# Three-way bf16 split of the layer-0 products moved from GpSimd to TensorE and ScalarE, with a third PSUM bank and new semaphores

A Trainium2 kernel in raw Bass, reviewed for correctness before it was run.

## The reference

~~~python
import numpy as np
import jax
import jax.numpy as jnp
def _softmax(x, axis=-1):
    return jax.nn.softmax(x, axis=axis)
def _gelu(x):
    return jax.nn.gelu(x, approximate=True)
def _silu(x):
    return jax.nn.silu(x)
def _sigmoid(x):
    return jax.nn.sigmoid(x)
def _layernorm(x, axis=-1, eps=1e-05):
    m = jnp.mean(x, axis=axis, keepdims=True)
    v = jnp.var(x, axis=axis, keepdims=True)
    return (x - m) / jnp.sqrt(v + eps)
def _scatter_add(tgt, idx, src, axis=0):
    return tgt.at[idx].add(src)
def _segment_sum(src, seg, n):
    return jax.ops.segment_sum(src, seg, n)
kernel_name = 'mk_gnn_resnorm_d2_gnn_r8_ed14ac'
def setup_inputs(seed: int=0):
    np.random.seed(seed)
    _w = jnp.asarray
    def _rec_inputs():
        import jax
        import jax.numpy as jnp
        _gk = jax.random.key(seed)
        x = -0.0003713 + 1 * jax.random.normal(jax.random.fold_in(_gk, 1), (6250, 256), jnp.float32)
        _s = jax.random.randint(jax.random.fold_in(_gk, 2), (50000,), 0, 6250, jnp.int32)
        _d = jax.random.randint(jax.random.fold_in(_gk, 3), (50000,), 0, 6250, jnp.int32)
        _loop = jnp.arange(6250, dtype=jnp.int32)
        src = jnp.concatenate([_s, _d, _loop])
        dst = jnp.concatenate([_d, _s, _loop])
        _o = jnp.argsort(dst, stable=True)
        src = src[_o]
        dst = dst[_o]
        edge_type_8 = jax.random.randint(jax.random.fold_in(_gk, 12), (106250,), 0, 8, jnp.int32)
        return (x, src, dst, edge_type_8)
    x, src, dst, edge_type_8 = _rec_inputs()
    def _L0_gnn_setup():
        import jax, jax.numpy as jnp
        import numpy as np
        N_NODES = 6250
        N_EDGES = 100000
        D_IN = 256
        D_OUT = 256
        key = jax.random.key(seed)
        k1, k2, k3, k4 = jax.random.split(key, 4)
        bound = 1.0 / np.sqrt(D_IN)
        vertex_features = jax.random.normal(k1, (N_NODES, D_IN), dtype=jnp.float32)
        edge_index = jax.random.randint(k2, (2, N_EDGES), 0, N_NODES, dtype=jnp.int32)
        w0 = jax.random.uniform(k3, (D_IN, D_OUT), minval=-bound, maxval=bound, dtype=jnp.float32)
        w1 = jax.random.uniform(k4, (D_IN, D_OUT), minval=-bound, maxval=bound, dtype=jnp.float32)
        return {'vertex_features': vertex_features, 'edge_index': edge_index, 'w0': w0, 'w1': w1}
    _L0_gnn_all = _L0_gnn_setup()
    _L0_gnn_in = {k: v for k, v in _L0_gnn_all.items() if k in ('w0', 'w1')}
    del _L0_gnn_all
    def _L1_gnn_setup():
        import jax, jax.numpy as jnp
        import numpy as np
        N, E, R, H, D = (3750, 37500, 8, 8, 32)
        IN_F = 256
        NEG_SLOPE = 0.2
        key = jax.random.key(seed)
        k = jax.random.split(key, 6)
        x = jax.random.normal(k[0], (N, IN_F), dtype=jnp.float32)
        W = jax.random.normal(k[1], (R, H * D, IN_F), dtype=jnp.float32) * 0.05
        attn_src = jax.random.normal(k[2], (H, D), dtype=jnp.float32) * 0.1
        attn_dst = jax.random.normal(k[3], (H, D), dtype=jnp.float32) * 0.1
        edge_index = jax.random.randint(k[4], (2, E), 0, N, dtype=jnp.int64) if jax.config.read('jax_enable_x64') else jax.random.randint(k[4], (2, E), 0, N, dtype=jnp.int32)
        edge_type = jax.random.randint(k[5], (E,), 0, R, dtype=edge_index.dtype)
        return dict(x=x, W=W, attn_src=attn_src, attn_dst=attn_dst, edge_index=edge_index, edge_type=edge_type)
    _L1_gnn_all = _L1_gnn_setup()
    _L1_gnn_in = {k: v for k, v in _L1_gnn_all.items() if k in ('W', 'attn_src', 'attn_dst')}
    del _L1_gnn_all
    return {'x': x, 'src': src, 'dst': dst, 'edge_type_8': edge_type_8, 'L0_gnn_w0': _L0_gnn_in['w0'], 'L0_gnn_w1': _L0_gnn_in['w1'], 'L1_gnn_W': _L1_gnn_in['W'], 'L1_gnn_attn_src': _L1_gnn_in['attn_src'], 'L1_gnn_attn_dst': _L1_gnn_in['attn_dst']}
def reference(x, src, dst, edge_type_8, L0_gnn_w0, L0_gnn_w1, L1_gnn_W, L1_gnn_attn_src, L1_gnn_attn_dst):
    import jax
    import jax.numpy as jnp
    def _L0_gnn_ref(vertex_features, edge_index, w0, w1):
        import jax, jax.numpy as jnp
        import numpy as np
        N_NODES = 6250
        N_EDGES = 100000
        D_IN = 256
        D_OUT = 256
        w0_features = vertex_features @ w0
        w1_features = vertex_features @ w1
        dst, src = (edge_index[0], edge_index[1])
        messages = w1_features[src]
        neighbours = jax.ops.segment_sum(messages, dst, num_segments=vertex_features.shape[0])
        return jax.nn.relu(w0_features + neighbours)
    def _L1_gnn_ref(x, W, attn_src, attn_dst, edge_index, edge_type):
        import jax, jax.numpy as jnp
        import numpy as np
        N, E, R, H, D = (3750, 37500, 8, 8, 32)
        IN_F = 256
        NEG_SLOPE = 0.2
        n = x.shape[0]
        r = W.shape[0]
        h, d = attn_src.shape
        h_all = jnp.einsum('nf,rof->rno', x, W).reshape(r, n, h, d)
        src, dst = (edge_index[0], edge_index[1])
        h_src = h_all[edge_type, src]
        h_dst = h_all[edge_type, dst]
        scores = jnp.einsum('ehd,hd->eh', h_src, attn_src) + jnp.einsum('ehd,hd->eh', h_dst, attn_dst)
        scores = jnp.where(scores > 0, scores, NEG_SLOPE * scores)
        amax = jnp.maximum(jax.ops.segment_max(scores, dst, num_segments=n), 0.0)
        w = jnp.exp(scores - amax[dst])
        denom = jax.ops.segment_sum(w, dst, num_segments=n) + 1e-12
        w = w / denom[dst]
        msg = h_src * w[..., None]
        out = jax.ops.segment_sum(msg, dst, num_segments=n)
        return out.reshape(n, h * d)
    edge_index = jnp.stack([src, dst])
    x = _layernorm(x + _L0_gnn_ref(x, edge_index, L0_gnn_w0, L0_gnn_w1), axis=-1)
    x = _layernorm(x + _L1_gnn_ref(x, L1_gnn_W, L1_gnn_attn_src, L1_gnn_attn_dst, edge_index, edge_type_8), axis=-1)
    return x
_drawn_inputs = setup_inputs
def setup_inputs(seed=0):
    import zlib
    import numpy as np
    out = dict(_drawn_inputs(seed))
    spreads = {}
    factors = {}
    for name, (base, spread) in spreads.items():
        noise = np.random.default_rng([zlib.crc32(name.encode()), seed]).standard_normal(out[name].shape)
        drawn = base * np.exp(spread * noise) if base else spread * noise
        out[name] = jnp.asarray(drawn.astype(out[name].dtype))
    for name, factor in factors.items():
        out[name] = (out[name] * factor).astype(out[name].dtype)
    return out
~~~

## The kernel before

This version passed the check below.

Parts that the change does not touch are left out, as marked.

~~~python
from contextlib import ExitStack
import concourse.bass as bass
from concourse import mybir
P = 128
F32 = mybir.dt.float32
BF16 = mybir.dt.bfloat16
F16 = mybir.dt.float16
I32 = mybir.dt.int32
ALU = mybir.AluOpType
ACT = mybir.ActivationFunctionType
X = mybir.AxisListType.X
BIG = 1.0e30
NO_NODE = 8191.0
LN_EPS = 1e-5
DEN_EPS = 1e-12
SLOPE = 0.2
def graph_layers(nc, x, xT, src, dst, etype, w0, w1, W, WT, attn_src, attn_dst, out):
    N, D = x.shape
    E = src.shape[0]
    R = W.shape[0]
    H, HD = attn_src.shape
    DC = D // P
    NT = -(-N // P) + 1
    NT += NT % 2
    NP_ = NT * P
    ET = -(-E // P)
    TAIL = E - (ET - 1) * P
    B = P // H
    NB = -(-(ET + NT - 2) // B)
    STEPS = B * NB
    BLK = -(-STEPS // P)
    KP = BLK * P
    FULL = (ET - 1) // P
    REST = (ET - 1) - FULL * P
    RH = R * H
    AW = D + H
    KW = 2 * P + 2
    SLOTS = B + 1
    assert D == H * HD and B * H == P
    BK = NT // 2
    SPAN = 2 * P
    KR = BLK * P
    FULLR = E // KR
    PP = 2
    TBG = PP * BLK
    TB = 2 * TBG
    NBT = -(-(-(-E // KR)) // (2 * PP))
    NG2 = 2 * NBT
    HC = P // 4
    WW = (TBG * P + BK * (2 * HC - 2)) // HC
    NPAIR = -(-BK // 2)
    HIGH = 4096
    SIDES = P // HC
    COLS = -(-((E + BK * (P - 1)) // P) // 8) * 8
    NG = COLS // 4
    RING = 5
    SEL = 3
    OH = COLS // 2
    MASKED = 9
    EARLY = 6
    GOES_AT, Q_AT = 33, 36
    JUMPS_AT = 8
    YW = 3 * D // 2
    assert WW <= P and COLS <= KR and OH <= 512 and E <= P * KR and NP_ * 512 < 2 ** 24
    assert WW * HC < HIGH and HIGH * HIGH <= 2 ** 24 and KR < HIGH and NPAIR <= 16
    assert OH % 4 == 0 and OH <= 512 and NT - 1 - Q_AT <= NBT // 2 and 2 * NBT * PP <= P
    def dram(name, shape, dt):
        return nc.dram_tensor(name, shape, dt, kind="Internal").ap()
    edge_rows_d = dram("edge_rows_d", [KP, 4 * P], F32)
    step_tile_d = dram("step_tile_d", [KP], I32)
    y_d = dram("y_d", [NP_, YW], F32)
# ... lines 72 to 79 left out
    with ExitStack() as ctx:
        def sb(name, shape, dt):
            return ctx.enter_context(nc.sbuf_tensor(name, shape, dt))
        def sem(name):
            return ctx.enter_context(nc.semaphore(name))
        nodes = sb("nodes", [P, NT * AW], F32)
        RW = 25888
        region = sb("region", [P, RW], F32)
        ZW = 4864 + NT * RH
        edge_z = sb("edge_z", [P, ZW], F32)
        type_t = sb("type_t", [P, KP], F32)
        local_t = sb("local_t", [P, KP], F32)
        idx_t = sb("idx_t", [P, KP], I32)
        ident = sb("ident", [P, P], F32)
        iota_row = sb("iota_row", [P, P], F32)
        iota_n = sb("iota_n", [P, SPAN], F32)
        pick = sb("pick", [P, H * SLOTS], F32)
        ones = sb("ones", [P, 1], F32)
        part = sb("part", [P, 1], F32)
        minus_half = sb("minus_half", [P, 2], F32)
        iota8 = sb("iota8", [P, R], F32)
        tile_row = sb("tile_row", [1, KP], I32)
        bucket_row = sb("bucket_row", [1, KR], I32)
        wab = sb("wab", [P, DC, 2 * RH], F32)
        job_row = sb("job_row", [1, 32], I32)
        ps = ctx.enter_context(nc.psum_tensor("ps", [P, 8, 512], F32))
        def view(base, at, *shape):
            n = 1
# ... lines 108 to 144 left out
        GA = o
# ... lines 146 to 176 left out
        win = [view16(region, GA, TB, WW)] + [view16(region, GA + TB * WW // 2 * n, TB // 2, WW, 2) for n in range(1, 4)]
        at = [view16(region, GA + 2 * TB * WW + TB * HC * n, 2, TB // 2, HC, 2) for n in range(3)]
        iota_h = view16(region, RW - COLS - COLS // 2, COLS)
        assert GA + 2 * TB * WW + 3 * TB * HC + KR <= RW - COLS - COLS // 2
        o = 0
        y_idx = view(edge_z, o, COLS).bitcast(I32); o += COLS
        y_local = view(edge_z, o, COLS); o += COLS
        w01 = view(edge_z, o, DC, 2 * D); o += 2 * DC * D
        x_t = [view(edge_z, o + 2 * DC * P * n, DC, 2 * P) for n in range(2)]; o += 4 * DC * P
        y_two = [view(edge_z, o + 2 * D * n, 2, D) for n in range(2)]; o += 4 * D
        misc = view(nodes, NT * D, NT * H)
        assert o <= 4864
        w_i, p_i = pair_i, bit_i
        v_col = view(region, GA + 2 * TB * WW + 3 * TB * HC, KR).bitcast(I32)
        sums0 = view(nodes, 0, NT * D)
        o = 0
        step_f = view(region, o, BLK, 4 * P)
        rows_i = view(region, o, 3, BLK, P).bitcast(I32); o += 3 * BLK * P
        firsts = view(region, o, KP); o += KP
# ... lines 196 to 289 left out
        rden = view(region, o, NT, H); o += NT * H
        res = [view(region, o + 2 * D * h, 2, D) for h in range(8)]; o += 16 * D
        fin = [view(region, o + D * h, D) for h in range(8)]; o += 8 * D
        minus_mean = [view(region, o + 2 * h, 2) for h in range(4)]; o += 8
        shift = [view(region, o + 2 * h, 2) for h in range(4)]; o += 8
        moments_at = [view(region, o + 4 * h, 2, 2) for h in range(4)]; o += 16
        veps_at = [view(region, o + 2 * h, 2) for h in range(4)]; o += 8
        rstd_at = [view(region, o + 2 * h, 2) for h in range(4)]; o += 8
        names = """pads_set edges_in acol_in w_in iotas setup sort_ps sort_in y_ps y_done y_kept bt_made masked counted v_made
            goes_made y_split scans summed wp_made split_made grids_made at_made at_filled win_v win_a moved halves_made s_near s_made
            o_ps y_ready segs0 sel0_near sel0_made added0 pool_turns rows_stored firsts_made step_rows steps_stored
            tables_ps tables_out local_out lasts_io near_kept firsts_io kl_kept links_io links_made wT_in relu_made
            stats_made stats_seen aggr_made veps_made rstd_made xn_made xt_ps xts_made unit_made unit_copied h_stored jobs_made
            begun mask_made st_near st_made b_made prod_made bsel_made z_made zl_made turned sloped run_made
            hm_made lev_ps lev_in swept picked_made fore_made drop_made carry_kept peaked shifted factors fm_made fm_ps
            scaled exps w_turned w_ready aparts sel_made acc_zero msgs segs added den_made rden_made res_made sum_made
            x2_ps fin_made""".split()
        (pads_set, edges_in, acol_in, w_in, iotas, setup, sort_ps, sort_in, y_ps, y_done, y_kept, bt_made, masked,
         counted, v_made, goes_made, y_split, scans, summed, wp_made, split_made, grids_made, at_made, at_filled, win_v, win_a, moved,
         halves_made, s_near, s_made, o_ps, y_ready, segs0, sel0_near, sel0_made, added0, pool_turns, rows_stored,
         firsts_made, step_rows, steps_stored, tables_ps, tables_out, local_out, lasts_io, near_kept, firsts_io,
         kl_kept, links_io, links_made, wT_in, relu_made, stats_made, stats_seen, aggr_made, veps_made, rstd_made,
         xn_made, xt_ps, xts_made, unit_made, unit_copied, h_stored, jobs_made, begun, mask_made, st_near, st_made,
         b_made, prod_made, bsel_made, z_made, zl_made, turned, sloped, run_made, hm_made, lev_ps, lev_in, swept,
         picked_made, fore_made, drop_made, carry_kept, peaked, shifted, factors, fm_made, fm_ps, scaled, exps,
         w_turned, w_ready, aparts, sel_made, acc_zero, msgs, segs, added, den_made, rden_made, res_made, sum_made,
         x2_ps, fin_made) = [sem(n) for n in names]
        xt_in = [sem(f"xt_in{h}") for h in range(2)]
# ... lines 318 to 328 left out
        ITN = NT // 2
        assert NT % 2 == 0
        SU = {}
        PS = {"counts": 1, "v": 2, "goes": 3, "q": 4, "bucket": 5, "wab": 6}
        IN = {"v": 2, "goes": 3, "q": 5, "w_f": 6, "bucket": 8, "cells": 8, "wab": 11}
# ... lines 334 to 339 left out
        def is_batch(b):
            return not isinstance(b, int) or 0 <= b < NB
        def in_batches(body):
            for i in range(-2, NB + 2):
                body(i)
        def on_scalar(k):
            return k % 4 == 0
        def y_tile_at(k):
            return Q_AT + k // 2 + 1 if k % 2 and Q_AT + k // 2 + 1 < NT else None
        def window_ready(eng, k):
            if on_scalar(k):
                eng.wait_ge(win_a, k // 4 + 1)
            else:
                eng.wait_ge(win_v, k - k // 4)
        AT = {"pads": 0, "wab": 1, "rows": 3, "firsts": 4, "tiles": 5, "gather": 19, "local": 22, "turn": 22, "edges": 26,
              "borders": 31, "whole": 36, "links": 43}
        USED = (E + BK * (P - 1)) // P
        NU = 10 * (BK - 1) + 6
        def done_at(t):
# ... lines 359 to 361 left out
        LATE = 25
        INVERSE = 11
# ... lines 364 to 371 left out
        def _(v):
            n = [0]
            def do(ins):
                n[0] += 1
                ins.then_inc(setup, 1)
                v.wait_ge(setup, n[0])
            v.memset(src_i, (2 * NPAIR + 2) * SPAN).then_inc(pads_set, 1)
            v.memset(dst_i, 0).then_inc(pads_set, 1)
            v.memset(minus_half[:, :], -0.5).then_inc(pads_set, 1)
            v.wait_ge(iotas, 2)
            do(v.tensor_copy(iota_row[:, :], it_i[:, 0:P]))
            do(v.tensor_copy(iota_h, it_i[:, 0:COLS]))
            do(v.tensor_copy(iota_n[:, :], it_i[:, 0:SPAN]))
            do(v.tensor_copy(part[:, :], pt_i))
            do(v.tensor_copy(iota8[:, :], it_i[:, 0:R]))
            do(v.tensor_scalar(four_i, it_i[:, 0:P], PP // 2, PP // 2, ALU.logical_shift_right, ALU.logical_shift_left))
            SU["iotas"] = n[0]
            do(v.tensor_scalar(ident[:, :], iota_row[:, :], part[:, 0:1], None, ALU.is_equal))
            do(v.memset(ones[:, :], 1.0))
            do(v.memset(center, HIGH * 1.5 - 0.5))
            do(v.memset(minus_one, -1.0))
            do(v.memset(start, 0.0))
            do(v.tensor_scalar(midway, iota_row[:, 0:NPAIR], 2.0, 0.75, ALU.mult, ALU.add))
            SU["midway"] = n[0]
            do(v.tensor_scalar(earlier, iota_row[:, :], part[:, 0:1], None, ALU.is_gt))
            do(v.tensor_copy(batch_first, four_i))
            do(v.tensor_scalar(batch_past, batch_first, float(PP), part[:, 0:1], ALU.add, ALU.is_gt))
            do(v.tensor_scalar(batch_first, batch_first, part[:, 0:1], None, ALU.is_gt))
# ... lines 400 to 414 left out
            v.wait_ge(masked, MASKED)
            v.wait_ge(counted, NPAIR - MASKED)
            do(v.tensor_copy(cnt_i[:, 0, :], cnt_all))
            do(v.tensor_scalar(cnt_i[:, 1, :], cnt_i[:, 0, :], 12, None, ALU.logical_shift_right))
            do(v.tensor_scalar(cnt_i[:, 0, :], cnt_i[:, 0, :], HIGH - 1, None, ALU.bitwise_and))
            v.tensor_copy(cnt, cnt_i.rearrange("p b t -> p t b")).then_inc(counted, 1)
            do(v.tensor_scalar(loc_i, src_i, SPAN - 1, None, ALU.bitwise_and))
            do(v.scalar_tensor_tensor(out=v_row, in0=dst_i, scalar=512.0, in1=loc_i, op0=ALU.mult, op1=ALU.add))
            do(v.tensor_scalar(inside, bt, float(BK), None, ALU.is_lt))
            v.scalar_tensor_tensor(out=v_row, in0=v_row, scalar=1.0, in1=inside, op0=ALU.add,
                                   op1=ALU.mult).then_inc(v_made, 1)
            v.wait_ge(v_made, 1)
            v.wait_ge(acol_in, 32)
            do(v.memset(blk, 0.0))
# ... lines 429 to 662 left out
            def link_rows():
                NBX = KP // B
# ... lines 665 to 964 left out
            def residual_stats(it):
# ... lines 966 to 968 left out
                else:
                    v.wait_ge(x2_ps, it // 2 + 1)
                v.wait_ge(aggr_made, 2 * (ITN + it))
                for h in range(2):
                    v.bn_stats(stats[h][:, :], res[it % 8][:, h, :] if par else ps[:, it // 2 % 4, h * D:(h + 1) * D]).then_inc(stats_made, 1)
                if it >= 4:
                    v.wait_ge(rstd_made, INVERSE * BK + 4 * (it - 4) + 4)
                for h in range(2):
                    v.wait_ge(stats_made, 2 * (ITN + it) + h + 1)
                    v.sem_inc(stats_seen, 1)
                    v.bn_aggr(moments_at[it % 4][:, h, :], stats[h][:, :]).then_inc(aggr_made, 1)
# ... lines 980 to 988 left out
        def _(sp):
            for a, w in enumerate((w1, w0)):
                sp.dma_start(w01[:, :, a * D:(a + 1) * D], w.rearrange("(c p) n -> p c n", p=P)).then_inc(w_in, 16)
            def load_chunk(it):
                if it >= 2:
                    sp.wait_ge(y_ps, 2 * (it - 1))
                some = min(2 * P, N - 2 * it * P)
                sp.dma_start(x_t[it % 2][:, :, 0:some], xT[:, 2 * it * P:2 * it * P + some]
                             .rearrange("(c p) n -> p c n", p=P)).then_inc(xt_in[it % 2], 16)
            load_chunk(0)
            sp.wait_ge(pads_set, 2)
# ... lines 1000 to 1007 left out
            for a, att in enumerate((attn_src, attn_dst)):
                sp.dma_start(acol[:, a, :], att.rearrange("h d -> (h d)").rearrange("(c p) -> p c", p=P),
                             allow_slow_non_contiguous=True).then_inc(acol_in, 16)
            for it in range(ITN):
                if it == 3:
                    sp.dma_start(w_first, W[0:R - 2].rearrange("r (c p) f -> p r c f", p=P)).then_inc(w_in, 16)
                    for n in range(2):
                        sp.dma_start(w_last[n], W[R - 2 + n].rearrange("(c p) f -> p c f", p=P)).then_inc(w_in, 16)
                if it + 2 < ITN:
                    load_chunk(it + 2)
                sp.wait_ge(y_split, 3 * it + 3)
                sp.dma_start(y_d[2 * it * P:2 * it * P + 2 * P, :].rearrange("(t p) n -> p t n", p=P),
                             y_words[it % 2]).then_inc(y_stored[it % 2], 16)
            sp.wait_ge(pads_set, 6)
            for a, arr in enumerate((dst, src, etype)):
                sp.dma_start(rows_i[:, a, 0:FULL, :],
                             arr[0:FULL * P * P].rearrange("(b p e) -> p b e", p=P, e=P)).then_inc(edges_in, 16)
                sp.dma_start(rows_i[0:REST, a, FULL, :],
                             arr[FULL * P * P:(ET - 1) * P].rearrange("(p e) -> p e", e=P)).then_inc(edges_in, 16)
                sp.dma_start(rows_i[REST:REST + 1, a, FULL, 0:TAIL],
# ... lines 1028 to 1033 left out
            def store_rows():
                sp.wait_ge(setup, SU["rows"])
                sp.dma_start(edge_rows_d.rearrange("(b p) n -> p b n", p=P), rows_f).then_inc(rows_stored, 16)
            def store_step_tiles():
                sp.wait_ge(setup, SU["tiles"])
                sp.dma_start(step_tile_d.rearrange("(b p) -> p b", p=P), j_i[:, 0:BLK],
                             allow_slow_non_contiguous=True).then_inc(steps_stored, 16)
                sp.wait_ge(steps_stored, 16)
                sp.dma_start(tile_row[:, :], step_tile_d.rearrange("(a k) -> a k", a=1)).then_inc(steps_stored, 16)
            def last_edges():
                sp.wait_ge(setup, SU["lasts"])
                sp.dma_start(last_d[0:1].rearrange("(a n) -> a n", a=1), dm[0:1, 0, 0:1]).then_inc(lasts_io, 16)
                sp.dma_start(last_d[1:1 + KP].rearrange("(b p) -> p b", p=P), dm[:, :, P],
                             allow_slow_non_contiguous=True).then_inc(lasts_io, 16)
                sp.wait_ge(lasts_io, 32)
                sp.dma_start(dm[:, :, 0], last_d[0:KP].rearrange("(b p) -> p b", p=P),
                             allow_slow_non_contiguous=True).then_inc(lasts_io, 16)
                sp.wait_ge(setup, SU["near"])
                sp.dma_start(near_d.rearrange("(b p e) -> p b e", p=P, e=P), near_bf).then_inc(near_kept, 16)
            def first_steps():
                sp.wait_ge(setup, SU["firsts_kept"])
                sp.dma_start(first_d[KP:KP + 1].rearrange("(a n) -> a n", a=1), dm[0:1, 0, 0:1]).then_inc(firsts_io, 16)
                sp.dma_start(first_d[0:KP].rearrange("(b p) -> p b", p=P), kl_rows[:, :, 0],
                             allow_slow_non_contiguous=True).then_inc(firsts_io, 16)
                sp.wait_ge(firsts_io, 32)
                sp.dma_start(kl_rows[:, :, P], first_d[1:KP + 1].rearrange("(b p) -> p b", p=P),
                             allow_slow_non_contiguous=True).then_inc(firsts_io, 16)
            def store_links():
                sp.wait_ge(setup, SU["kl"])
                for n, col in enumerate((KW - 1, P + 1)):
                    sp.dma_start(whole_d[n, :].rearrange("(b p) -> p b", p=P), kl_rows[:, :, col],
# ... lines 1065 to 1149 left out
            for it in range(ITN - 7, ITN - 1):
                store_out(it)
            sp.wait_ge(fin_made, NT - 1)
            sp.dma_start(out[(NT - 2) * P:N, :], fin[2 * ((ITN - 1) % 4)][0:N - (NT - 2) * P, :]).then_inc(stored[(ITN - 1) % 4], 16)
            for n in range(4):
                sp.wait_ge(stored[n], 32 * ((ITN + 2 - n) // 4) + (16 if n == (ITN - 1) % 4 else 0))
        @block.gpsimd
        def _(g):
# ... lines 1158 to 1161 left out
            def gather_columns(c):
                if c >= RING:
                    g.wait_ge(segs0, 4 * (c - RING) + 4)
                for u in range(4):
                    k = 4 * c + u
                    g.indirect_dma_start(rows0[c % RING][:, u, :], None, y_d,
                                         bass.IndirectOffsetOnAxis(ap=y_idx[:, k:k + 1], axis=0),
                                         bounds_check=node_bound, oob_is_err=True).then_inc(gath0[c % RING], 16)
            def gather_step_rows():
                g.wait_ge(setup, SU["tiles"])
                g.wait_ge(rows_stored, 16)
                for b in range(BLK):
                    g.indirect_dma_start(step_f[:, b, :], None, edge_rows_d,
                                         bass.IndirectOffsetOnAxis(ap=i_i[:, b:b + 1], axis=0),
                                         bounds_check=KP - 1, oob_is_err=True).then_inc(step_rows, 16)
            def split(it):
                y, parts = y_two[it % 2], y_parts[it % 2]
                g.wait_ge(y_kept, 4 * it + 4)
                g.tensor_tensor(y, y, parts[:, :, 0, :], ALU.subtract).then_inc(y_split, 1)
                g.wait_ge(y_split, 3 * it + 1)
                g.tensor_copy(parts[:, :, 1, :], y).then_inc(y_split, 1)
                g.wait_ge(y_split, 3 * it + 2)
                g.tensor_tensor(parts[:, :, 2, :], y, parts[:, :, 1, :], ALU.subtract).then_inc(y_split, 1)
            for it in range(ITN):
                if it == JUMPS_AT:
                    g.wait_ge(goes_made, 1)
                    g.tensor_tensor(jumps, jumps, wd[:, 1, :].unsqueeze(1).to_broadcast([P, WW, BK]),
                                    ALU.mult).then_inc(goes_made, 1)
                split(it)
            for h in range(2):
                g.wait_ge(y_stored[h], 16 * ((ITN + 1 - h) // 2))
            g.wait_ge(y_ready, 1)
            for c in range(NG + LATE):
                if c < NG:
                    if 4 * c <= OH < 4 * c + 4:
                        g.wait_ge(y_ready, 2)
                    gather_columns(c)
                if c == AT["gather"]:
                    gather_step_rows()
            g.wait_ge(h_stored, 16 * (NT - 1))
            ha_rows = ha_d.rearrange("n (r w) -> (n r) w", w=AW)
            def gather(b, s):
                for q in range(4):
                    g.wait_ge(segs, B * b + 4 * q + 4)
                    g.sem_inc(pool_turns, 1)
                    for u in range(4):
                        k = 4 * q + u
                        g.indirect_dma_start(rows[s][:, k, :], None, ha_rows,
                                             bass.IndirectOffsetOnAxis(ap=idx_t[:, B * b + k:B * b + k + 1], axis=0),
                                             bounds_check=row_bound, oob_is_err=True).then_inc(gath[s][q], 16)
            g.wait_ge(begun, 1)
            for b in range(NB):
                gather(b, b % 4)
            def finish(it):
                n = it % 4
                g.wait_ge(aggr_made, 2 * (ITN + it) + 2)
                if it >= 4:
                    g.wait_ge(fin_made, 2 * it - 6)
# ... lines 1220 to 1222 left out
                g.tensor_tensor(rstd_at[n], veps_at[n], minus_half[:, :], ALU.pow).then_inc(rstd_made, 1)
                g.wait_ge(rstd_made, INVERSE * BK + 4 * it + 3)
                g.tensor_tensor(shift[n], minus_mean[n], rstd_at[n], ALU.mult).then_inc(rstd_made, 1)
            for it in range(ITN):
                finish(it)
        @block.scalar
        def _(a):
            def by_blocks(row):
                return row.rearrange("p (t b) -> p b t", b=BLK)
            def keep_products(tile):
                par, h = tile // 2 % 2, tile % 2
                a.wait_ge(y_ps, tile + 1)
                if tile >= 4 and h == 0:
                    a.wait_ge(y_split, 3 * (tile // 2) - 3)
                    a.wait_ge(y_stored[par], 16 * ((tile // 2 - 2) // 2 + 1))
                a.copy(y_two[par][:, h, :], ps[:, tile % 2, 0:D]).then_inc(y_kept, 1)
                a.copy(y_parts[par][:, h, 0, :], ps[:, tile % 2, 0:D]).then_inc(y_kept, 1)
                a.copy(sums0[:, tile * D:(tile + 1) * D], ps[:, tile % 2, D:2 * D]).then_inc(y_done, 1)
            near_turns = [0]
            keep_products(0)
            a.wait_ge(setup, SU["midway"])
            a.wait_ge(bt_made, 1)
            for t in range(MASKED, NPAIR):
                k = t - MASKED
                if k >= 2:
                    a.wait_ge(counted, k - 1)
                a.activation(far[k % 2], bt, ACT.Abs, bias=midway[:, t:t + 1], scale=-1.0).then_inc(s_near, 1)
                near_turns[0] += 1
                a.wait_ge(s_near, near_turns[0])
                a.activation(masks[t], far[k % 2], ACT.Relu, bias=center, scale=float(2 - 2 * HIGH),
                             accum_out=cnt_all[:, t:t + 1]).then_inc(counted, 1)
                keep_products(k + 1)
            for tile in range(NPAIR - MASKED + 1, EARLY):
# ... lines 1256 to 1260 left out
            for tile in range(EARLY, Q_AT + 1):
                keep_products(tile)
                if tile == GOES_AT:
                    a.wait_ge(sort_ps, PS["goes"])
                    a.copy(goes_i[0:WW, :], ps[0:WW, 7, P:2 * P]).then_inc(sort_in, 1)
            a.copy(grid_p, iota_row[:, 0:HC].unsqueeze(2).to_broadcast([P, HC, 2])).then_inc(grids_made, 1)
            a.copy(grid_w, iota_row[:, 0:WW].unsqueeze(2).to_broadcast([P, WW, 2])).then_inc(grids_made, 1)
            a.wait_ge(sort_ps, PS["q"])
            for n, blocks in enumerate((slice(0, 4), slice(4, BLK))):
                a.activation(by_blocks(q_i)[:, blocks, :],
                             ps[:, 6 + n, 0:(blocks.stop - blocks.start) * P].rearrange("p (b t) -> p b t", t=P),
                             ACT.Relu, bias=minus_one).then_inc(sort_in, 1)
            a.wait_ge(wp_made, 2)
            a.copy(w_f, w_i).then_inc(sort_in, 1)
            a.wait_ge(sort_in, IN["w_f"])
            def windows_of(k, first, end):
                if k >= 4 and first == 0:
                    a.wait_ge(moved, k - 3)
                to = win[k % 4]
                for j in range(first, end):
                    last = a.activation(to[:, j, :], iota_row[:, 0:WW], ACT.Abs, bias=w_f[:, TB * k + j:TB * k + j + 1],
                                        scale=-1.0)
                if end == TB:
                    last.then_inc(s_near, 1)
                    near_turns[0] += 1
                    a.wait_ge(s_near, near_turns[0])
                    a.activation(to, to, ACT.Relu, bias=ones[:, 0:1], scale=-1.0).then_inc(win_a, 1)
            windows_of(0, 0, TB)
            for k in range(NBT):
                ahead = k // 4 * 4 + 4
                if ahead < NBT:
                    windows_of(ahead, TBG // 2 * (k % 4), TBG // 2 * (k % 4) + TBG // 2)
                if y_tile_at(k) is not None:
                    keep_products(y_tile_at(k))
                if k == 2:
                    a.wait_ge(sort_ps, PS["bucket"])
                    a.copy(bucket_row[0:1, 0:512], ps[0:1, 6, :]).then_inc(sort_in, 1)
                    a.copy(bucket_row[0:1, 512:KR], ps[0:1, 7, 0:KR - 512]).then_inc(sort_in, 1)
            a.wait_ge(o_ps, NBT)
            a.wait_ge(y_stored[1], 16 * (ITN // 2))
            for h in range(2):
                a.activation(cells_i[:, h * OH:(h + 1) * OH], ps[:, 4 + h, 0:OH], ACT.Copy, scale=128.0).then_inc(sort_in, 1)
            a.wait_ge(y_ready, 3)
# ... lines 1304 to 1320 left out
            def turned_tables(b):
                a.wait_ge(tables_ps, b + 1)
                cols = slice(b * P, b * P + P)
                a.copy(type_t[:, cols], ps[:, 6, 0:P])
                a.copy(idx_t[:, cols], ps[:, 6, P:2 * P]).then_inc(tables_out, 1)
            a.wait_ge(jobs_made, 1)
            table_regs = [a.alloc_register(f"table_job{k}") for k in range(BK - 1)]
            a.load(table_regs, job_row[0:1, 0:BK - 1])
            jobs = [a.snap(r, min_val=0, max_val=BK - 2) for r in table_regs] + [BK - 1]
            LONE = 2 * min(t for t in range(BK) if unit_at(t, 0) >= NG) - 1
            def copy_nodes(t):
                a.wait_ge(xt_ps, t + 1)
                a.copy(xts[t % 2], ps[:, 7, :].rearrange("p (h c n) -> p h c n", h=2, c=DC)).then_inc(xts_made, 1)
            def copy_unit(t, n, h, q):
                bank = 4 + n % 2
# ... lines 1336 to 1430 left out
            for it in range(ITN):
                normalise(it)
        @block.tensor
        def _(t):
            def turn_rows(row, bank):
                for b in range(BLK):
                    mm = t.transpose(ps[:, bank + b // 4, (b % 4) * P:(b % 4) * P + P], row[:, b * P:b * P + P], ident[:, :])
                return mm
            t.wait_ge(w_in, 32)
            def products(tile):
                it, h = tile // 2, tile % 2
                if h == 0:
                    t.wait_ge(xt_in[it % 2], 16 * (it // 2 + 1))
                if tile >= 2:
                    t.wait_ge(y_done, tile - 1)
                for c in range(DC):
                    mm = t.matmul(ps[:, tile % 2, :], lhsT=x_t[it % 2][:, c, h * P:(h + 1) * P], rhs=w01[:, c, :],
                                  start=(c == 0), stop=(c == DC - 1))
                mm.then_inc(y_ps, 1)
            for tile in range(EARLY):
                products(tile)
            t.wait_ge(counted, NPAIR - MASKED + 1)
            for n, lhsT in enumerate((earlier, batch_first, batch_past, ones[:, 0:1].to_broadcast([P, P]))):
                mm = t.matmul(ps[:, 7, BK * n:BK * n + BK], lhsT=lhsT,
                              rhs=cnt.rearrange("p t b -> p (t b)")[:, 0:BK], start=True, stop=True)
            mm.then_inc(sort_ps, 1)
            t.wait_ge(v_made, 1)
            turn_rows(v_row, 4).then_inc(sort_ps, 1)
            for tile in range(EARLY, Q_AT + 1):
                products(tile)
                if tile == GOES_AT:
                    t.wait_ge(goes_made, 3)
                    t.transpose(ps[0:WW, 7, P:2 * P], goes_row, ident[:, :]).then_inc(sort_ps, 1)
            t.wait_ge(summed, NPAIR + 2)
            t.wait_ge(sort_in, IN["goes"])
            turn_rows(q_row, 6).then_inc(sort_ps, 1)
            def move(k):
                t.wait_ge(at_filled, 2 * k + 2)
                window_ready(t, k)
                if k >= 2:
                    t.wait_ge(halves_made, k - 1)
                else:
                    t.wait_ge(sort_in, IN["v"])
                for j in range(TB):
                    mm = t.matmul(ps[0:WW, 2 + k % 2, j // TBG * 2 * HC:j // TBG * 2 * HC + 2 * HC],
                                  lhsT=win[k % 4][:, j, :] if on_scalar(k) else win[k % 4][:, j // 2, :, j % 2],
                                  rhs=at[k % 3][:, :, j // 2, :, j % 2],
                                  start=(j % TBG == 0), stop=(j % TBG == TBG - 1))
                mm.then_inc(moved, 1)
            def settle(k):
                t.wait_ge(halves_made, k + 1)
                t.wait_ge(s_made, 2 * k + 2)
                for s in range(2):
                    for n in range(2):
                        for h in range(2):
                            mm = t.matmul(ps[:, 4 + h, 0:OH], lhsT=halves[k % 2][0:WW, s, n, :],
                                          rhs=S_c[k % 2][s][0:WW, h * OH:(h + 1) * OH], start=(k == 0 and s == 0 and n == 0),
                                          stop=(k == NBT - 1 and s == 1 and n == 1))
                mm.then_inc(o_ps, 1)
            for k in range(NBT):
                move(k)
                if k:
                    settle(k - 1)
                if y_tile_at(k) is not None:
                    products(y_tile_at(k))
                if k == 1:
                    t.wait_ge(setup, SU["bucket"])
                    t.wait_ge(sort_in, IN["q"])
                    for b in range(BLK):
                        mm = t.matmul(ps[0:1, 6 + b // 4, (b % 4) * P:(b % 4) * P + P], lhsT=b_f[:, b:b + 1], rhs=ident[:, :],
                                      start=True, stop=True)
                    mm.then_inc(sort_ps, 1)
            settle(NBT - 1)
            t.wait_ge(sort_in, IN["bucket"])
            t.wait_ge(y_done, NT)
            def sum_columns(c):
                t.wait_ge(gath0[c % RING], 64 * (c // RING + 1))
                t.wait_ge(sel0_made, c + 1)
                for u in range(4):
                    if c:
                        t.wait_ge(added0, 4 * (c - 1) + u + 1)
                    for h in range(2):
                        for k in range(3):
                            mm = t.matmul(ps[:, u, h * D:(h + 1) * D], lhsT=sel0[c % SEL][:, u, h * P:(h + 1) * P],
                                          rhs=parts0[c % RING][:, u, k, :], start=(k == 0), stop=(k == 2))
                    mm.then_inc(segs0, 1)
            def small_weights():
                t.wait_ge(setup, SU["blk"])
                t.wait_ge(w_in, 16 * 5)
                for fc in range(DC):
                    for r in range(R):
                        for c in range(DC):
                            mm = t.matmul(ps[:, 6, fc * 2 * RH + r * 2 * H:fc * 2 * RH + (r + 1) * 2 * H],
                                          lhsT=w_nat[r][:, c, fc * P:(fc + 1) * P], rhs=blk[:, c, :],
                                          start=(c == 0), stop=(c == DC - 1))
                mm.then_inc(sort_ps, 1)
            def first_edges():
                t.wait_ge(setup, SU["firsts"])
                t.wait_ge(sort_in, IN["wab"])
                for b in range(BLK):
                    mm = t.matmul(ps[:, 6 + b // 4, (b % 4) * P:(b % 4) * P + P], lhsT=cf[:, b:b + 1].to_broadcast([P, P]),
                                  rhs=ident[:, :], start=True, stop=True)
                mm.then_inc(firsts_made, 1)
            def turn_tables(b):
                t.wait_ge(setup, SU["local"])
                if b >= 1:
                    t.wait_ge(tables_out, b)
                    t.wait_ge(local_out, b)
                for n in range(2):
                    t.transpose(ps[:, 6, n * P:n * P + P], step_f[:, b, (n + 2) * P:(n + 3) * P], ident[:, :])
                t.transpose(ps[:, 6, 2 * P:3 * P], step_local[:, b, :], ident[:, :]).then_inc(tables_ps, 1)
            def turn_nodes(job):
                par = job % 2
# ... lines 1544 to 1546 left out
                for h in range(2):
                    for c in range(DC):
                        mm = t.transpose(ps[:, 7, (h * DC + c) * P:(h * DC + c + 1) * P],
                                         xn[par][:, h, c * P:(c + 1) * P], ident[:, :])
                mm.then_inc(xt_ps, 1)
            def table_unit(job, n, h, q):
                par = job % 2
# ... lines 1554 to 1671 left out
def kernel(x, src, dst, edge_type_8, L0_gnn_w0, L0_gnn_w1, L1_gnn_W, L1_gnn_attn_src, L1_gnn_attn_dst):
# ... lines 1673 to 1686 left out
    aps = {k: nc.dram_tensor(k + "_in", a.shape, mybir.dt.from_np(a.dtype), kind="ExternalInput").ap()
           for k, a in arrays.items()}
    out = nc.dram_tensor("out", (n, d), F32, kind="ExternalOutput").ap()
# ... lines 1690 to 1693 left out
~~~

## The change

Each neighbour product `y` is stored as three bf16 parts whose sum carries the fp32 value. The remainders are now formed in PSUM: a matmul of `minus_ident` with the part just stored subtracts it from the bank, and ScalarE copies out the next part. This removes the GpSimd `split` chain and the `y_two` buffers. The early product tiles rotate over banks 0, 1 and 6, so the subtractions of one tile interleave with the products of the next.

~~~diff
--- before.py
+++ after.py
@@ -58,9 +58,8 @@
     OH = COLS // 2
     MASKED = 9
     EARLY = 6
     GOES_AT, Q_AT = 33, 36
-    JUMPS_AT = 8
     YW = 3 * D // 2
     assert WW <= P and COLS <= KR and OH <= 512 and E <= P * KR and NP_ * 512 < 2 ** 24
     assert WW * HC < HIGH and HIGH * HIGH <= 2 ** 24 and KR < HIGH and NPAIR <= 16
     assert OH % 4 == 0 and OH <= 512 and NT - 1 - Q_AT <= NBT // 2 and 2 * NBT * PP <= P
@@ -94,8 +93,9 @@
         iota_row = sb("iota_row", [P, P], F32)
         iota_n = sb("iota_n", [P, SPAN], F32)
         pick = sb("pick", [P, H * SLOTS], F32)
         ones = sb("ones", [P, 1], F32)
+        minus_ident = sb("minus_ident", [P, P], BF16)
         part = sb("part", [P, 1], F32)
         minus_half = sb("minus_half", [P, 2], F32)
         iota8 = sb("iota8", [P, R], F32)
         tile_row = sb("tile_row", [1, KP], I32)
@@ -182,9 +182,8 @@
         y_idx = view(edge_z, o, COLS).bitcast(I32); o += COLS
         y_local = view(edge_z, o, COLS); o += COLS
         w01 = view(edge_z, o, DC, 2 * D); o += 2 * DC * D
         x_t = [view(edge_z, o + 2 * DC * P * n, DC, 2 * P) for n in range(2)]; o += 4 * DC * P
-        y_two = [view(edge_z, o + 2 * D * n, 2, D) for n in range(2)]; o += 4 * D
         misc = view(nodes, NT * D, NT * H)
         assert o <= 4864
         w_i, p_i = pair_i, bit_i
         v_col = view(region, GA + 2 * TB * WW + 3 * TB * HC, KR).bitcast(I32)
@@ -295,18 +294,18 @@
         moments_at = [view(region, o + 4 * h, 2, 2) for h in range(4)]; o += 16
         veps_at = [view(region, o + 2 * h, 2) for h in range(4)]; o += 8
         rstd_at = [view(region, o + 2 * h, 2) for h in range(4)]; o += 8
         names = """pads_set edges_in acol_in w_in iotas setup sort_ps sort_in y_ps y_done y_kept bt_made masked counted v_made
-            goes_made y_split scans summed wp_made split_made grids_made at_made at_filled win_v win_a moved halves_made s_near s_made
+            goes_made y_mid y_low y_rest scans summed wp_made split_made grids_made at_made at_filled win_v win_a moved halves_made s_near s_made
             o_ps y_ready segs0 sel0_near sel0_made added0 pool_turns rows_stored firsts_made step_rows steps_stored
             tables_ps tables_out local_out lasts_io near_kept firsts_io kl_kept links_io links_made wT_in relu_made
             stats_made stats_seen aggr_made veps_made rstd_made xn_made xt_ps xts_made unit_made unit_copied h_stored jobs_made
             begun mask_made st_near st_made b_made prod_made bsel_made z_made zl_made turned sloped run_made
             hm_made lev_ps lev_in swept picked_made fore_made drop_made carry_kept peaked shifted factors fm_made fm_ps
             scaled exps w_turned w_ready aparts sel_made acc_zero msgs segs added den_made rden_made res_made sum_made
             x2_ps fin_made""".split()
         (pads_set, edges_in, acol_in, w_in, iotas, setup, sort_ps, sort_in, y_ps, y_done, y_kept, bt_made, masked,
-         counted, v_made, goes_made, y_split, scans, summed, wp_made, split_made, grids_made, at_made, at_filled, win_v, win_a, moved,
+         counted, v_made, goes_made, y_mid, y_low, y_rest, scans, summed, wp_made, split_made, grids_made, at_made, at_filled, win_v, win_a, moved,
          halves_made, s_near, s_made, o_ps, y_ready, segs0, sel0_near, sel0_made, added0, pool_turns, rows_stored,
          firsts_made, step_rows, steps_stored, tables_ps, tables_out, local_out, lasts_io, near_kept, firsts_io,
          kl_kept, links_io, links_made, wT_in, relu_made, stats_made, stats_seen, aggr_made, veps_made, rstd_made,
          xn_made, xt_ps, xts_made, unit_made, unit_copied, h_stored, jobs_made, begun, mask_made, st_near, st_made,
@@ -345,8 +344,10 @@
         def on_scalar(k):
             return k % 4 == 0
         def y_tile_at(k):
             return Q_AT + k // 2 + 1 if k % 2 and Q_AT + k // 2 + 1 < NT else None
+        def y_bank(tile):
+            return (0, 1, 6)[tile % 3] if tile <= Q_AT else tile % 2
         def window_ready(eng, k):
             if on_scalar(k):
                 eng.wait_ge(win_a, k // 4 + 1)
             else:
@@ -386,8 +387,10 @@
             do(v.tensor_copy(iota8[:, :], it_i[:, 0:R]))
             do(v.tensor_scalar(four_i, it_i[:, 0:P], PP // 2, PP // 2, ALU.logical_shift_right, ALU.logical_shift_left))
             SU["iotas"] = n[0]
             do(v.tensor_scalar(ident[:, :], iota_row[:, :], part[:, 0:1], None, ALU.is_equal))
+            do(v.tensor_scalar(minus_ident[:, :], ident[:, :], -1.0, None, ALU.mult))
+            SU["minus"] = n[0]
             do(v.memset(ones[:, :], 1.0))
             do(v.memset(center, HIGH * 1.5 - 0.5))
             do(v.memset(minus_one, -1.0))
             do(v.memset(start, 0.0))
@@ -1014,9 +1017,9 @@
                     for n in range(2):
                         sp.dma_start(w_last[n], W[R - 2 + n].rearrange("(c p) f -> p c f", p=P)).then_inc(w_in, 16)
                 if it + 2 < ITN:
                     load_chunk(it + 2)
-                sp.wait_ge(y_split, 3 * it + 3)
+                sp.wait_ge(y_low, 2 * it + 2)
                 sp.dma_start(y_d[2 * it * P:2 * it * P + 2 * P, :].rearrange("(t p) n -> p t n", p=P),
                              y_words[it % 2]).then_inc(y_stored[it % 2], 16)
             sp.wait_ge(pads_set, 6)
             for a, arr in enumerate((dst, src, etype)):
@@ -1173,22 +1176,10 @@
                 for b in range(BLK):
                     g.indirect_dma_start(step_f[:, b, :], None, edge_rows_d,
                                          bass.IndirectOffsetOnAxis(ap=i_i[:, b:b + 1], axis=0),
                                          bounds_check=KP - 1, oob_is_err=True).then_inc(step_rows, 16)
-            def split(it):
-                y, parts = y_two[it % 2], y_parts[it % 2]
-                g.wait_ge(y_kept, 4 * it + 4)
-                g.tensor_tensor(y, y, parts[:, :, 0, :], ALU.subtract).then_inc(y_split, 1)
-                g.wait_ge(y_split, 3 * it + 1)
-                g.tensor_copy(parts[:, :, 1, :], y).then_inc(y_split, 1)
-                g.wait_ge(y_split, 3 * it + 2)
-                g.tensor_tensor(parts[:, :, 2, :], y, parts[:, :, 1, :], ALU.subtract).then_inc(y_split, 1)
-            for it in range(ITN):
-                if it == JUMPS_AT:
-                    g.wait_ge(goes_made, 1)
-                    g.tensor_tensor(jumps, jumps, wd[:, 1, :].unsqueeze(1).to_broadcast([P, WW, BK]),
-                                    ALU.mult).then_inc(goes_made, 1)
-                split(it)
+            g.wait_ge(goes_made, 1)
+            g.tensor_tensor(jumps, jumps, wd[:, 1, :].unsqueeze(1).to_broadcast([P, WW, BK]), ALU.mult).then_inc(goes_made, 1)
             for h in range(2):
                 g.wait_ge(y_stored[h], 16 * ((ITN + 1 - h) // 2))
             g.wait_ge(y_ready, 1)
             for c in range(NG + LATE):
@@ -1228,17 +1219,30 @@
         @block.scalar
         def _(a):
             def by_blocks(row):
                 return row.rearrange("p (t b) -> p b t", b=BLK)
-            def keep_products(tile):
+            def high_part(tile):
                 par, h = tile // 2 % 2, tile % 2
                 a.wait_ge(y_ps, tile + 1)
                 if tile >= 4 and h == 0:
-                    a.wait_ge(y_split, 3 * (tile // 2) - 3)
                     a.wait_ge(y_stored[par], 16 * ((tile // 2 - 2) // 2 + 1))
-                a.copy(y_two[par][:, h, :], ps[:, tile % 2, 0:D]).then_inc(y_kept, 1)
-                a.copy(y_parts[par][:, h, 0, :], ps[:, tile % 2, 0:D]).then_inc(y_kept, 1)
-                a.copy(sums0[:, tile * D:(tile + 1) * D], ps[:, tile % 2, D:2 * D]).then_inc(y_done, 1)
+                a.copy(y_parts[par][:, h, 0, :], ps[:, y_bank(tile), 0:D]).then_inc(y_kept, 1)
+            def own_part(tile):
+                a.copy(sums0[:, tile * D:(tile + 1) * D], ps[:, y_bank(tile), D:2 * D]).then_inc(y_done, 1)
+            def middle_part(tile):
+                a.wait_ge(y_rest, 2 * tile + 1)
+                a.copy(y_parts[tile // 2 % 2][:, tile % 2, 1, :], ps[:, y_bank(tile), 0:D]).then_inc(y_mid, 1)
+            def low_part(tile):
+                a.wait_ge(y_rest, 2 * tile + 2)
+                a.copy(y_parts[tile // 2 % 2][:, tile % 2, 2, :], ps[:, y_bank(tile), 0:D]).then_inc(y_low, 1)
+            def keep_products(tile):
+                high_part(tile)
+                if tile not in (0, EARLY):
+                    low_part(tile - 1)
+                own_part(tile)
+                middle_part(tile)
+                if tile in (EARLY - 1, Q_AT):
+                    low_part(tile)
             near_turns = [0]
             keep_products(0)
             a.wait_ge(setup, SU["midway"])
             a.wait_ge(bt_made, 1)
@@ -1290,9 +1294,13 @@
                 ahead = k // 4 * 4 + 4
                 if ahead < NBT:
                     windows_of(ahead, TBG // 2 * (k % 4), TBG // 2 * (k % 4) + TBG // 2)
                 if y_tile_at(k) is not None:
-                    keep_products(y_tile_at(k))
+                    high_part(y_tile_at(k))
+                    own_part(y_tile_at(k))
+                if k and y_tile_at(k - 1) is not None:
+                    middle_part(y_tile_at(k - 1))
+                    low_part(y_tile_at(k - 1))
                 if k == 2:
                     a.wait_ge(sort_ps, PS["bucket"])
                     a.copy(bucket_row[0:1, 0:512], ps[0:1, 6, :]).then_inc(sort_in, 1)
                     a.copy(bucket_row[0:1, 512:KR], ps[0:1, 7, 0:KR - 512]).then_inc(sort_in, 1)
@@ -1436,18 +1444,35 @@
                 for b in range(BLK):
                     mm = t.transpose(ps[:, bank + b // 4, (b % 4) * P:(b % 4) * P + P], row[:, b * P:b * P + P], ident[:, :])
                 return mm
             t.wait_ge(w_in, 32)
+            def product(tile, c):
+                it, h = tile // 2, tile % 2
+                if c == 0:
+                    if h == 0:
+                        t.wait_ge(xt_in[it % 2], 16 * (it // 2 + 1))
+                    back = 3 if tile <= Q_AT else 2
+                    if tile >= back:
+                        t.wait_ge(y_done, tile - back + 1)
+                        t.wait_ge(y_low, tile - back + 1)
+                mm = t.matmul(ps[:, y_bank(tile), :], lhsT=x_t[it % 2][:, c, h * P:(h + 1) * P], rhs=w01[:, c, :],
+                              start=(c == 0), stop=(c == DC - 1))
+                if c == DC - 1:
+                    mm.then_inc(y_ps, 1)
+            def rest(tile, n):
+                t.wait_ge((y_kept, y_mid)[n], tile + 1)
+                if tile == 0 and n == 0:
+                    t.wait_ge(setup, SU["minus"])
+                t.matmul(ps[:, y_bank(tile), 0:D], lhsT=minus_ident[:, :], rhs=y_parts[tile // 2 % 2][:, tile % 2, n, :],
+                         start=False, stop=True, skip_group_check=True).then_inc(y_rest, 1)
             def products(tile):
-                it, h = tile // 2, tile % 2
-                if h == 0:
-                    t.wait_ge(xt_in[it % 2], 16 * (it // 2 + 1))
-                if tile >= 2:
-                    t.wait_ge(y_done, tile - 1)
                 for c in range(DC):
-                    mm = t.matmul(ps[:, tile % 2, :], lhsT=x_t[it % 2][:, c, h * P:(h + 1) * P], rhs=w01[:, c, :],
-                                  start=(c == 0), stop=(c == DC - 1))
-                mm.then_inc(y_ps, 1)
+                    product(tile, c)
+                    if tile not in (0, EARLY):
+                        rest(tile - 1, c)
+                if tile in (EARLY - 1, Q_AT):
+                    for n in range(2):
+                        rest(tile, n)
             for tile in range(EARLY):
                 products(tile)
             t.wait_ge(counted, NPAIR - MASKED + 1)
             for n, lhsT in enumerate((earlier, batch_first, batch_past, ones[:, 0:1].to_broadcast([P, P]))):
@@ -1488,12 +1513,17 @@
                                           stop=(k == NBT - 1 and s == 1 and n == 1))
                 mm.then_inc(o_ps, 1)
             for k in range(NBT):
                 move(k)
+                if k and y_tile_at(k - 1) is not None:
+                    rest(y_tile_at(k - 1), 0)
                 if k:
                     settle(k - 1)
+                if k and y_tile_at(k - 1) is not None:
+                    rest(y_tile_at(k - 1), 1)
                 if y_tile_at(k) is not None:
-                    products(y_tile_at(k))
+                    for c in range(DC):
+                        product(y_tile_at(k), c)
                 if k == 1:
                     t.wait_ge(setup, SU["bucket"])
                     t.wait_ge(sort_in, IN["q"])
                     for b in range(BLK):
@@ -1502,8 +1532,9 @@
                     mm.then_inc(sort_ps, 1)
             settle(NBT - 1)
             t.wait_ge(sort_in, IN["bucket"])
             t.wait_ge(y_done, NT)
+            t.wait_ge(y_low, NT)
             def sum_columns(c):
                 t.wait_ge(gath0[c % RING], 64 * (c // RING + 1))
                 t.wait_ge(sel0_made, c + 1)
                 for u in range(4):
~~~

## The check

The check is the build for the chip, then a run in the instruction-level simulator with its race detector on. The run must end, and the outputs must be finite and agree with the reference within bounds. The ways it can end:

A. it passes
B. a data race: two accesses to the same memory (SBUF, PSUM or DRAM) that nothing orders, a PSUM bank conflict among them
C. a semaphore race: a wait that different increments can meet, or an increment or clear that is not ordered with a wait and can change what the wait sees
D. deadlock or hang: instructions wait on each other for ever, whether the build finds the cycle, the simulator stops, or the run times out
E. NaN or inf turns up in an output or on the way
F. wrong values: finite, but they differ from the reference by more than the check allows
G. a read of memory that was never written or still holds another tile's data, or an access out of bounds
H. the build refuses the kernel: no space, an operand or instruction that the hardware rules do not allow, or a check of the builder such as low-precision accumulation
I. the chip stops the program with an error

## The review, before the run

Sizes: NT = 50, ITN = 25, DC = 2, BLK = 7, NBT = 30. Tiles 0–36 run before the move loop. Tiles 37–49 run at k = 1, 3, …, 25.

**Least trusted: `own_part(tile)` against `rest(tile, 0)`.**
- A product fills one whole bank. Columns 0:D hold the neighbour term and columns D:2D the node's own term.
- ScalarE runs `high_part(tile)`, which increments `y_kept`, then sometimes `low_part(tile - 1)`. It then runs `own_part(tile)`, which reads `ps[:, y_bank(tile), D:2 * D]` and increments `y_done`.
- TensorE's `rest(tile, 0)` waits on `(y_kept, y_mid)[n]`, here `y_kept >= tile + 1`. It then writes `ps[:, y_bank(tile), 0:D]`.
- Nothing makes that write wait for `y_done >= tile + 1`. The nearest wait, in `product(tile + 1, 0)`, is `t.wait_ge(y_done, tile - back + 1)` evaluated for the next tile. With back = 3 it asks only for `y_done >= tile - 1`.
- So a TensorE write and a ScalarE read touch the same bank and the same partitions, unordered, in every tile. The columns are disjoint, but the Trainium skill's PSUM page says engines collide per bank and quadrant, disjoint columns included.
- Tile 37 shows it most directly. ScalarE issues `high_part(37)` and then `own_part(37)`. TensorE, after `move(2)`, needs only `y_kept >= 38`, so it can write bank 1 during the own copy.
- The earlier version had no such overlap here. TensorE re-entered a bank only after `y_done`, the last of its three reads.
- `rest(tile, 1)` is safe, because `y_mid` is incremented after `own_part` on the in-order ScalarE.

**Bank reuse: safe.**
- For tiles up to 36, tile t reuses the bank of t−3 and waits for `y_done` and `y_low` >= t−2.
- Tile 37 (bank 1, last used by 34) waits for 36. Tile 38 (bank 0, last used by 36) waits for 37.
- Bank 6 is last used by tile 35. `rest(36, 1)` waits for `y_mid >= 37`, which follows `low_part(35)` on ScalarE, so `turn_rows(q_row, 6)` comes after it.
- Before that, visible TensorE work uses banks 4, 5 and 7.
- `sum_columns` gains `t.wait_ge(y_low, NT)`.

**Counts: safe.**
- `y_rest` rises in the order (0,0), (0,1), (1,0), …, matching `2 * tile + 1` and `2 * tile + 2`.
- `y_kept`, `y_mid`, `y_low` and `y_done` each rise once per tile, in tile order, to 50.
- The exceptions at tiles 0, 5, 6 and 36 match on both engines: `low_part(5)` and `low_part(36)` run at once, beside both `rest` calls.

**Deadlock: none found.**
- `middle_part(t)` needs `rest(t, 0)`, which follows `product(t + 1, 0)`. Its waits on ScalarE ask only for `y_done >= t - 1` and `y_low >= t - 1`, already given.
- Chunk it+2 is loaded before the store wait `y_low >= 2 * it + 2`.
- In the move loop, the middle and low copies at k meet both `rest` calls at k. `windows_of` still finishes a window batch before the `move` that needs it.

**`y_parts` reuse: safe.** A store waits for `y_low`, which follows both `rest` reads of its tiles. `high_part` waits for the store two chunks back.

**GpSimd: safe.** `jumps` still waits for `goes_made >= 1`. Later loads follow it through goes, TensorE and `y_low`.

**Written bits and numerics: safe.** The product sets the bits of all 512 columns, so `start=False` accumulates. Subtracting a bf16 rounding in fp32 is exact, and so is the second subtraction. Padding columns of `x_t` hold finite old data.

**Build: safe.** `minus_ident` adds 256 bytes per partition, about 210.6 kB of 213 kB in the visible allocations. The two semaphore lists agree in order, and `SU["minus"]` is set in the vector block.

Chances: A 27%, B 60%, C 2%, D 4%, E 1%, F 2%, G 1%, H 2%, I 1%.

Forecast: B

## The result

The version failed with a data race.

~~~text
PsumBankConflict: PSUM bank conflict (core 0): PE WRITE(ps) and the earlier Activation READ(ps) both use PSUM bank 0, partitions 0-31, and nothing orders them: the earlier instruction is Activation instruction #2 and engine PE is only synchronized with Activation instructions through #1. Two engines may not access one 2048-byte PSUM bank within the same 32-partition quadrant at the same time, reads included and whether or not their bytes overlap (here partitions 0-127 on Activation and 0-127 on PE): the bank is one single-ported RAM per partition and the hardware does not arbitrate. On trn2 the NEFF runs to completion and NRT reports TRAINIUM_NC_ERROR_TYPE_PSUM_COLLISION (NRT_EXEC_COMPLETED_WITH_ERR, code 1004), a colliding read can return corrupted data and a colliding Activation or DVE write is mostly dropped; measured for every pairing of a PE write, an Activation read or write and a DVE read or write in one block, clean across quadrants and across banks. Order the two with a semaphore wait, or put them on different banks. (neuron-cc's scheduler fences such pairs, in a pass concourse does not run; Tile serializes the accesses to each PSUM bank.)
Prior Instruction I-28733 : ACT TensorCopy out=[dt.float32@nodes_set:[[13200, 128], [1, 256]]] in=[dt.float32@ps_set+256:[[4096, 128], [1, 256]]]  update:S[y_done]++1
Current Instruction I-35121 :  PE Matmult wait:S[setup]>=8 out=[dt.float32@ps_set:[[4096, 128], [1, 256]]] in=[dt.bfloat16@local_t_set:[[1792, 128], [1, 256]], dt.bfloat16@minus_ident_set:[[128, 128], [1, 128]]] start_tensor_calc=False stop_tensor_calc=True tile_size=(128, 128) tile_position=(0, 0)  update:S[y_rest]++1
Prior Instruction Traceback:
  File
~~~

## The repair

A later version passed the same check. Against the failing version:

~~~diff
--- before.py
+++ after.py
@@ -1230,21 +1230,21 @@
                 a.copy(sums0[:, tile * D:(tile + 1) * D], ps[:, y_bank(tile), D:2 * D]).then_inc(y_done, 1)
             def middle_part(tile):
                 a.wait_ge(y_rest, 2 * tile + 1)
                 a.copy(y_parts[tile // 2 % 2][:, tile % 2, 1, :], ps[:, y_bank(tile), 0:D]).then_inc(y_mid, 1)
             def low_part(tile):
                 a.wait_ge(y_rest, 2 * tile + 2)
                 a.copy(y_parts[tile // 2 % 2][:, tile % 2, 2, :], ps[:, y_bank(tile), 0:D]).then_inc(y_low, 1)
             def keep_products(tile):
                 high_part(tile)
+                own_part(tile)
                 if tile not in (0, EARLY):
                     low_part(tile - 1)
-                own_part(tile)
                 middle_part(tile)
                 if tile in (EARLY - 1, Q_AT):
                     low_part(tile)
             near_turns = [0]
             keep_products(0)
             a.wait_ge(setup, SU["midway"])
             a.wait_ge(bt_made, 1)
             for t in range(MASKED, NPAIR):
                 k = t - MASKED
@@ -1454,18 +1454,20 @@
                     if tile >= back:
                         t.wait_ge(y_done, tile - back + 1)
                         t.wait_ge(y_low, tile - back + 1)
                 mm = t.matmul(ps[:, y_bank(tile), :], lhsT=x_t[it % 2][:, c, h * P:(h + 1) * P], rhs=w01[:, c, :],
                               start=(c == 0), stop=(c == DC - 1))
                 if c == DC - 1:
                     mm.then_inc(y_ps, 1)
             def rest(tile, n):
                 t.wait_ge((y_kept, y_mid)[n], tile + 1)
+                if n == 0:
+                    t.wait_ge(y_done, tile + 1)
                 if tile == 0 and n == 0:
                     t.wait_ge(setup, SU["minus"])
                 t.matmul(ps[:, y_bank(tile), 0:D], lhsT=minus_ident[:, :], rhs=y_parts[tile // 2 % 2][:, tile % 2, n, :],
                          start=False, stop=True, skip_group_check=True).then_inc(y_rest, 1)
             def products(tile):
                 for c in range(DC):
                     product(tile, c)
                     if tile not in (0, EARLY):
                         rest(tile - 1, c)
~~~

## Which parts matter

Each of these was run through the same check:

- only the part of the repair at lines 1239 to 1241 (from `if tile not in (0, EARLY):`) of the failing version: failed with a data race, as before
- only the part of the repair at lines 1463 to 1463 (from `if tile == 0 and n == 0:`) of the failing version: passed the check

## Why

Each product tile fills one PSUM bank. Columns 0:D hold the neighbour term and columns D:2D hold the node's own term. In the failing version ScalarE reads both halves, and nothing stops TensorE from going back into the same bank before the second of those reads is done.

On ScalarE, `keep_products(0)` first runs `high_part(0)`, whose copy ends in `.then_inc(y_kept, 1)`. It skips `low_part` for tile 0. It then runs `own_part(0)`, which copies `ps[:, y_bank(tile), D:2 * D]` and increments `y_done`. These are Activation instructions #1 and #2.

On TensorE, `products(1)` issues `product(1, 0)` and then `rest(0, 0)`. The waits of `rest(0, 0)` are `t.wait_ge((y_kept, y_mid)[n], tile + 1)`, here `y_kept >= 1`, and the wait on `SU["minus"]`. Its matmul then accumulates into `ps[:, y_bank(tile), 0:D]`, which is bank 0.

`y_kept >= 1` proves that instruction #1 is done and says nothing about #2. `product(1, 0)` adds no wait on `y_done`, because `tile >= back` is false for tile 1 with back = 3.

The message fits this trip exactly. The PE instruction waits for `S[setup]>=8`, a wait that `rest` issues only for `tile == 0 and n == 0`. Counting the `do` calls gives 8 at `minus_ident`. It updates `y_rest`. The earlier instruction reads `ps_set+256`, writes 256 columns of `nodes_set` and updates `y_done`, so it is `own_part(0)`. The columns are disjoint, but the bank and the partitions are the same.

Later tiles have the same gap. The waits on `y_done` that TensorE's tile code issues before `rest(tile, 0)` ask at most for `y_done >= tile - 1`. The run stopped at the first case, so no tool message shows the later ones.

The repair has two parts, and the runs of parts decide between them. The added lines `if n == 0:` and `t.wait_ge(y_done, tile + 1)` in `rest` passed when applied alone. They cure the race. `y_done` is attached to the own copy itself, so the subtraction cannot start until ScalarE has finished reading the bank's other half. The wait applies to every tile, including those handled in the move loop, where `rest` is also called. `rest(tile, 1)` needs nothing more, because it follows `rest(tile, 0)` on TensorE and also waits for `y_mid`.

Moving `own_part(tile)` ahead of `low_part(tile - 1)` failed alone with a data race, as before. For tile 0 it changes nothing, since `low_part` is skipped there and the order is high, own, middle either way. For the other tiles of `keep_products` except tile 6 (`EARLY`) it lets `y_done` rise earlier, but `own_part` still follows the copy that raises `y_kept`, and TensorE gains no wait.

The wait alone also cannot deadlock with the old order. `own_part(t)` then stands behind `low_part(t - 1)`, which needs `rest(t - 1, 1)`. TensorE issues `rest(t - 1, 1)` before `rest(t, 0)`.

The move presumably shortens TensorE's new wait. No timing is shown, so that gain is not settled.

## On a chip

It can do harm on a chip: the Trainium skill's page "PSUM — Partial Sum Buffer" reports that a TensorE write and a ScalarE read overlapping in one bank and quadrant raise `PSUM_COLLISION` with status 1004, even at disjoint columns, and that colliding reads mostly return wrong data. Here the damaged read would be the own term copied into `sums0`. Whether the two overlap in time in this kernel was not run.

## The review in hindsight

The review found the fault and forecast the right letter. The deciding step was to treat the bank as the unit of conflict and to compare what `rest(tile, 0)` waits for with the last ScalarE read of that bank. It noted that "Nothing makes that write wait for `y_done >= tile + 1`" and worked out that, with back = 3, the next product asks only for `y_done >= tile - 1`.

Contrasting this with the earlier version, where TensorE came back only after `y_done`, showed that the change had introduced the overlap. The separate check that `rest(tile, 1)` is covered by `y_mid` agrees with the repair, which adds a wait only for n = 0.

It called tile 37 the most direct case, while the run stopped at tile 0. Tile 0 has the same adjacent high and own copies, so the argument is unaffected.

## What to carry to other kernels

When a change lets TensorE write a PSUM bank again, list every access to that bank on the other engines and find, for each one issued before the write, the wait that covers it, whichever columns it touches. A semaphore incremented by the first of several copies says nothing about the copies after it. Here moving `own_part` ahead of `low_part` did not replace a wait on the writer, because it still stood after the copy that raises `y_kept`; that alone still failed, while the single added wait passed.
